# A change to a kernel

A Trainium2 kernel in raw Bass. Each change is traced through the code before it is run; then its result is given, and at the end why.

## The inputs

The reference program's inputs, by name, type and shape:

~~~text
x: float32 [64, 64, 512]
cond_1024: float32 [64, 256]
L0_cond_W3: float32 [256, 512]
L0_cond_b3: float32 [512]
L0_cond_W2: float32 [512, 512]
L0_cond_b2: float32 [512]
L0_ffn_w_up_q: int32 [2048, 512]
L0_ffn_w_up_scale: float32 [2048, 8]
L0_ffn_b_up: float32 [2048]
L0_ffn_w_up_lora_a: float32 [512, 16]
L0_ffn_w_up_lora_b: float32 [16, 2048]
L0_ffn_w_down_q: int32 [512, 2048]
L0_ffn_w_down_scale: float32 [512, 32]
L0_ffn_b_down: float32 [512]
L0_ffn_w_down_lora_a: float32 [2048, 16]
L0_ffn_w_down_lora_b: float32 [16, 512]
~~~

## The kernel

This version passes the check below.

~~~python
from contextlib import ExitStack
import concourse.bass as bass
from concourse import mybir
P = 128
QUAD = 32
BANK = 512
PARTS = 3
ALU = mybir.AluOpType
ACT = mybir.ActivationFunctionType
AXIS_X = mybir.AxisListType.X
F32 = mybir.dt.float32
F32R = mybir.dt.float32r
I32 = mybir.dt.int32
def adaln_ffn(nc, x, cond, w3, w2, biases, q_up, q_down, narrow, records, out):
    BLOCKS, _, KD, ROWS = x.shape
    KC, BATCH = cond.shape[1], cond.shape[2]
    D = KD * P
    NH = q_up.shape[1]
    SEQ = 64
    PER_BLOCK = ROWS // SEQ
    ZERO_POINT = 7.5
    X2_SLOTS, XM_SLOTS, FULL_SLOTS = 3, 2, 2
    LAG = 2
    HELD = NH - LAG
    EVACS = NH + KD
    CHUNKS = 2 * NH
    Q_GROUPS = [(0, 1), (1, 2), (2, 4), (4, 8), (8, NH)]
    REC_FIRST = 2
    assert ROWS == BANK and BLOCKS >= 3 and KD == 4
    with ExitStack() as ctx:
        base = (nc.sbuf_base + 63) // 64 * 64
        size = {}
        place = {}
        at = base
        for name, count in [
            ("w_up_hi", NH * D), ("w_up_lo", NH * D), ("w_down_hi", NH * D), ("w_down_lo", NH * D),
            ("w2_hi", KD * D), ("w2_lo", KD * D), ("x_in", KD * ROWS), ("res", KD * ROWS),
            ("xm_hi", XM_SLOTS * ROWS), ("xm_lo", XM_SLOTS * ROWS), ("x1_hi", KD * ROWS), ("x1_lo", KD * ROWS),
            ("x2_hi", X2_SLOTS * ROWS), ("x2_lo", X2_SLOTS * ROWS), ("full", FULL_SLOTS * ROWS),
            ("gate", KD * BATCH), ("sums", KD * PER_BLOCK), ("biases", biases.shape[1]), ("narrow", 3 * D),
        ]:
            place[name] = at
            at += (4 * count + 31) // 32 * 32
        ctx.enter_context(nc.sbuf_tensor("arena", [P, (at - nc.sbuf_base + 3) // 4 + 8], F32))
        def sb(name, shape, dt, over=None, skip=0):
            return nc.alloc_sbuf_tensor_at(name, shape, dt, offset=place[over or name] + skip)
        w_up_hi = sb("w_up_hi", [P, NH, KD, P], F32R)
        w_up_lo = sb("w_up_lo", [P, NH, KD, P], F32R)
        w_down_hi = sb("w_down_hi", [P, NH, D], F32R)
        w_down_lo = sb("w_down_lo", [P, NH, D], F32R)
        w2_hi = sb("w2_hi", [P, KD, D], F32R)
        w2_lo = sb("w2_lo", [P, KD, D], F32R)
        x_in = sb("x_in", [P, KD, ROWS], F32)
        res = sb("res", [P, KD, ROWS], F32)
        xm_hi = sb("xm_hi", [P, XM_SLOTS, ROWS], F32R)
        xm_lo = sb("xm_lo", [P, XM_SLOTS, ROWS], F32R)
        x1_hi = sb("x1_hi", [P, KD, ROWS], F32R)
        x1_lo = sb("x1_lo", [P, KD, ROWS], F32R)
        x2_hi = sb("x2_hi", [P, X2_SLOTS, ROWS], F32R)
        x2_lo = sb("x2_lo", [P, X2_SLOTS, ROWS], F32R)
        full = sb("full", [P, FULL_SLOTS, ROWS], F32)
        gate = sb("gate", [P, KD, BATCH], F32)
        sums = sb("sums", [P, KD, PER_BLOCK], F32)
        bias = sb("biases", [P, biases.shape[1]], F32)
        b_up, b_down = bias[:, 0:NH], bias[:, NH:NH + KD]
        b2, b3 = bias[:, NH + KD:NH + 2 * KD], bias[:, NH + 2 * KD:NH + 3 * KD]
        narrow_r = sb("narrow", [P, 3, D], F32R)
        scale_down, lora_up, lora_down = narrow_r[:, 0, :], narrow_r[:, 1, :], narrow_r[:, 2, :]
        codes_up = sb("codes_up", [P, NH, D], I32, over="w_up_lo")
        codes_down = sb("codes_down", [P, NH, D], I32, over="w_down_lo")
        REC = 3 * P
        REC_SKIP = 4 * NH * (D - REC)
        raw_narrow = sb("raw_narrow", [P, 4, D], F32, over="w_up_hi")
        raw_records = sb("raw_records", [P, NH, REC], F32, over="w_up_hi", skip=REC_SKIP)
        record = sb("record", [P, NH, REC], F32R, over="w_down_hi", skip=REC_SKIP)
        raw_w2 = sb("raw_w2", [P, KD, D], F32, over="w_down_hi")
        assert 4 * 4 * D <= REC_SKIP
        weight = sb("weight", [P, 2, D], F32, over="res")
        expand_up = sb("expand_up", [P, D], F32R, over="res", skip=2 * 4 * D)
        raw_w3 = sb("raw_w3", [P, KC, D], F32, over="x2_hi")
        raw_cond = sb("raw_cond", [P, KC, BATCH], F32, over="x2_lo")
        acc = [ctx.enter_context(nc.psum_tensor(f"acc{m}", [P, BANK], F32)) for m in range(KD)]
        up_ps = [ctx.enter_context(nc.psum_tensor(f"up_ps{m}", [P, BANK], F32)) for m in range(2)]
        scale_ps = ctx.enter_context(nc.psum_tensor("scale_ps", [P, BANK], F32))
        lora_ps = ctx.enter_context(nc.psum_tensor("lora_ps", [P, BANK], F32))
        w2_ps = [up_ps[0], up_ps[1], scale_ps, lora_ps]
        def sem(name):
            return ctx.enter_context(nc.semaphore(name))
        cond_loaded, bias_loaded, narrow_loaded = sem("cond_loaded"), sem("bias_loaded"), sem("narrow_loaded")
        w2_loaded = [sem(f"w2_loaded{k}") for k in range(KD)]
        record_loaded = [sem(f"record_loaded{g}") for g in range(2)]
        codes_loaded = [sem(f"codes_loaded{g}") for g in range(len(Q_GROUPS))]
        x_loaded = [sem(f"x_loaded{k}") for k in range(KD)]
        res_loaded, out_stored = sem("res_loaded"), sem("out_stored")
        w2_cast, w2_split = sem("w2_cast"), sem("w2_split")
        narrow_cast, narrow_split = sem("narrow_cast"), sem("narrow_split")
        record_cast, record_split = sem("record_cast"), sem("record_split")
        gate_ready, gate_done = sem("gate_ready"), sem("gate_done")
        scale_ready, lora_ready = sem("scale_ready"), sem("lora_ready")
        dequant_done, weight_full, weight_hi, weight_ready = (
            sem("dequant_done"), sem("weight_full"), sem("weight_hi"), sem("weight_ready"))
        summed, shifted, modulated = sem("summed"), sem("shifted"), sem("modulated")
        xm_hi_done, xm_split = sem("xm_hi_done"), sem("xm_split")
        w2_step_done = sem("w2_step_done")
        product_ready, relu_done, act_hi_done, act_split = (
            sem("product_ready"), sem("relu_done"), sem("act_hi_done"), sem("act_split"))
        down_done = sem("down_done")
        acc_done, out_ready = sem("acc_done"), sem("out_ready")
        def before(block):
            return KD + EVACS * block
        block = ctx.enter_context(nc.Block())
        @block.sync
        def _(sp):
            def load_x(b):
                for k in range(KD):
                    sp.dma_start(x_in[:, k, :], x[b, :, k, :]).then_inc(x_loaded[k], 16)
            def load_res(b):
                sp.dma_start(res[:], x[b]).then_inc(res_loaded, 16)
            def store(b):
                for m in range(KD):
                    sp.wait_ge(out_ready, b * KD + m + 1)
                    sp.dma_start(out[b, :, m, :], res[:, m, :]).then_inc(out_stored, 16)
            sp.dma_start(x_in[:, 0, :], x[0, :, 0, :]).then_inc(x_loaded[0], 16)
            sp.dma_start(raw_w2[:, 0, :], w2[:, 0, :]).then_inc(w2_loaded[0], 16)
            for k in range(1, KD):
                sp.dma_start(x_in[:, k, :], x[0, :, k, :]).then_inc(x_loaded[k], 16)
                sp.dma_start(raw_w2[:, k, :], w2[:, k, :]).then_inc(w2_loaded[k], 16)
            sp.dma_start(raw_narrow[:], narrow[:]).then_inc(narrow_loaded, 16)
            for g, (a, b) in enumerate([(0, REC_FIRST), (REC_FIRST, NH)]):
                sp.dma_start(raw_records[:, a:b, :], records[:, a:b, :]).then_inc(record_loaded[g], 16)
                if g == 0:
                    sp.dma_start(codes_up[:, 0:1, :], q_up[:, 0:1, :]).then_inc(codes_loaded[0], 16)
                    sp.dma_start(codes_down[:, 0:1, :], q_down[:, 0:1, :]).then_inc(codes_loaded[0], 16)
            for g, (a, b) in enumerate(Q_GROUPS):
                if g > 0:
                    sp.dma_start(codes_up[:, a:b, :], q_up[:, a:b, :]).then_inc(codes_loaded[g], 16)
                    sp.dma_start(codes_down[:, a:b, :], q_down[:, a:b, :]).then_inc(codes_loaded[g], 16)
            sp.wait_ge(xm_split, KD)
            load_x(1)
            sp.wait_ge(weight_ready, CHUNKS)
            load_res(0)
            store(0)
            with sp.Fori(1, BLOCKS - 1) as b:
                sp.wait_ge(xm_split, b * KD + KD)
                load_x(b + 1)
                sp.wait_ge(out_stored, b * (16 * KD))
                load_res(b)
                store(b)
            sp.wait_ge(out_stored, (BLOCKS - 1) * (16 * KD))
            load_res(BLOCKS - 1)
            store(BLOCKS - 1)
            sp.wait_ge(out_stored, BLOCKS * 16 * KD)
        @block.scalar
        def _(act):
            def relu_tile(source, bias_col, n, ahead):
                act.wait_ge(product_ready, n + 1)
                if not (isinstance(n, int) and n < FULL_SLOTS):
                    act.wait_ge(act_split, n - FULL_SLOTS + 1)
                act.activation(full[:, ahead % FULL_SLOTS, :], source, ACT.Relu, bias=bias_col).then_inc(relu_done, 1)
            def weight_high(c):
                j = c // 2
                dest = w_up_hi[:, j].rearrange("p k h -> p (k h)") if c % 2 == 0 else w_down_hi[:, j, :]
                act.wait_ge(weight_full, c + 1)
                act.copy(dest, weight[:, c % 2, :]).then_inc(weight_hi, 1)
            act.dma_start(raw_cond[:], cond[:]).then_inc(cond_loaded, 16)
            act.dma_start(raw_w3[:], w3[:]).then_inc(cond_loaded, 16)
            act.dma_start(bias[:], biases[:]).then_inc(bias_loaded, 16)
            act.wait_ge(bias_loaded, 16)
            for m in range(KD):
                act.wait_ge(gate_ready, m + 1)
                act.activation(gate[:, m, :], w2_ps[m][:, 0:BATCH], ACT.Relu, bias=b3[:, m:m + 1]).then_inc(gate_done, 1)
            for k in range(KD):
                act.wait_ge(w2_loaded[k], 16)
                act.copy(w2_hi[:, k, :], raw_w2[:, k, :]).then_inc(w2_cast, 1)
            act.wait_ge(narrow_loaded, 16)
            act.copy(expand_up[:], raw_narrow[:, 0, :]).then_inc(narrow_cast, 1)
            act.copy(narrow_r[:], raw_narrow[:, 1:4, :]).then_inc(narrow_cast, 1)
            for g, (a, b) in enumerate([(0, REC_FIRST), (REC_FIRST, NH)]):
                act.wait_ge(record_loaded[g], 16)
                act.copy(record[:, a:b, :], raw_records[:, a:b, :]).then_inc(record_cast, 1)
            weight_high(0)
            for m in range(KD):
                relu_tile(acc[m][:], b2[:, m:m + 1], m, m)
            weight_high(1)
            weight_high(2)
            def body(b, first, last):
                for j in range(NH):
                    relu_tile(up_ps[j % 2][:], b_up[:, j:j + 1], b * EVACS + (KD + j), j)
                    if first:
                        for c in (2 * j + 3, 2 * j + 4):
                            if c < CHUNKS:
                                weight_high(c)
                if not last:
                    for m in range(KD):
                        relu_tile(w2_ps[m][:], b2[:, m:m + 1], b * EVACS + (KD + NH + m), m)
            body(0, True, False)
            with act.Fori(1, BLOCKS - 1) as b:
                body(b, False, False)
            body(BLOCKS - 1, False, True)
        @block.gpsimd
        def _(pool):
            for k in range(KD):
                pool.wait_ge(w2_cast, k + 1)
                pool.tensor_tensor(w2_lo[:, k, :], raw_w2[:, k, :], w2_hi[:, k, :].bitcast(F32),
                                   ALU.subtract).then_inc(w2_split, 1)
            def split_records(g, a, b):
                pool.wait_ge(record_cast, g + 1)
                dest = record[2 * QUAD:P, a:b, P:REC]
                pool.tensor_tensor(dest, raw_records[2 * QUAD:P, a:b, P:REC], dest.bitcast(F32),
                                   ALU.subtract).then_inc(record_split, 1)
            pool.wait_ge(w2_split, KD)
            split_records(0, 0, REC_FIRST)
            pool.wait_ge(narrow_cast, 2)
            pool.tensor_tensor(scale_down[2 * QUAD:P, :], raw_narrow[2 * QUAD:P, 1, :],
                               scale_down[2 * QUAD:P, :].bitcast(F32), ALU.subtract).then_inc(record_split, 1)
            split_records(1, REC_FIRST, NH)
        @block.vector
        def _(dve):
            def modulate(k, b):
                tile = x_in[:, k, :].rearrange("p (b n) -> p b n", n=SEQ)
                dve.wait_ge(x_loaded[k], b * 16 + 16)
                dve.tensor_reduce(sums[:, k, :], tile, AXIS_X, ALU.add).then_inc(summed, 1)
                dve.wait_ge(summed, b * KD + (k + 1))
                dve.scalar_tensor_tensor(out=tile, in0=tile, scalar=float(SEQ),
                                         in1=sums[:, k, :].unsqueeze(2).to_broadcast([P, PER_BLOCK, SEQ]),
                                         op0=ALU.mult, op1=ALU.add).then_inc(shifted, 1)
                dve.wait_ge(shifted, b * KD + (k + 1))
                if isinstance(b, int) and b == 0:
                    dve.wait_ge(gate_done, KD)
                g = gate[:, k, bass.ds(b * PER_BLOCK, PER_BLOCK)]
                dve.tensor_tensor(tile, tile, g.unsqueeze(2).to_broadcast([P, PER_BLOCK, SEQ]),
                                  ALU.mult).then_inc(modulated, 1)
            def split_xm(k, b):
                s = k % XM_SLOTS
                dve.wait_ge(modulated, b * KD + (k + 1))
                if k >= XM_SLOTS:
                    dve.wait_ge(w2_step_done, b * (KD - XM_SLOTS) + (k - XM_SLOTS + 1))
                dve.tensor_copy(xm_hi[:, s, :], x_in[:, k, :]).then_inc(xm_hi_done, 1)
                dve.wait_ge(xm_hi_done, b * KD + (k + 1))
                dve.tensor_tensor(xm_lo[:, s, :], x_in[:, k, :], xm_hi[:, s, :].bitcast(F32),
                                  ALU.subtract).then_inc(xm_split, 1)
            def split_act(hi, lo, n, slot):
                source = full[:, slot % FULL_SLOTS, :]
                dve.wait_ge(relu_done, n + 1)
                dve.tensor_copy(hi, source).then_inc(act_hi_done, 1)
                dve.wait_ge(act_hi_done, n + 1)
                dve.tensor_tensor(lo, source, hi.bitcast(F32), ALU.subtract).then_inc(act_split, 1)
            def dequantize(c):
                j, whole = c // 2, weight[:, c % 2, :]
                codes = (codes_up, codes_down)[c % 2][:, j, :]
                group = next(g for g, (a, b) in enumerate(Q_GROUPS) if a <= j < b)
                if c % 2 == 0 and j == Q_GROUPS[group][0]:
                    dve.wait_ge(codes_loaded[group], 32)
                dve.wait_ge(scale_ready, c + 1)
                if c >= 2:
                    dve.wait_ge(weight_ready, c - 1)
                dve.scalar_tensor_tensor(out=whole, in0=codes, scalar=-ZERO_POINT, in1=scale_ps[:],
                                         op0=ALU.add, op1=ALU.mult).then_inc(dequant_done, 1)
                dve.wait_ge(dequant_done, c + 1)
                dve.wait_ge(lora_ready, c + 1)
                dve.tensor_tensor(whole, whole, lora_ps[:], ALU.add).then_inc(weight_full, 1)
            def weight_low(c):
                j = c // 2
                pair = ((w_up_hi, w_up_lo) if c % 2 == 0 else (w_down_hi, w_down_lo))
                hi, lo = (w[:, j].rearrange("p k h -> p (k h)") if c % 2 == 0 else w[:, j, :] for w in pair)
                dve.wait_ge(weight_hi, c + 1)
                dve.tensor_tensor(lo, weight[:, c % 2, :], hi.bitcast(F32), ALU.subtract).then_inc(weight_ready, 1)
            def split_narrow():
                dve.wait_ge(narrow_cast, 2)
                for q in (1, 3):
                    rows = slice(q * QUAD, (q + 1) * QUAD)
                    dve.tensor_tensor(narrow_r[rows, 1:3, :], raw_narrow[rows, 2:4, :],
                                      narrow_r[rows, 1:3, :].bitcast(F32), ALU.subtract).then_inc(narrow_split, 1)
            for k in range(KD):
                modulate(k, 0)
                split_xm(k, 0)
            split_narrow()
            dequantize(0)
            for m in range(KD):
                split_act(x1_hi[:, m, :], x1_lo[:, m, :], m, m)
                if m == 0:
                    weight_low(0)
            dequantize(1)
            dequantize(2)
            weight_low(1)
            def body(b, first, last):
                for j in range(NH):
                    s = j % X2_SLOTS
                    if j >= X2_SLOTS:
                        dve.wait_ge(down_done, b * (NH - 1) + (j - X2_SLOTS + 1))
                    split_act(x2_hi[:, s, :], x2_lo[:, s, :], b * EVACS + (KD + j), j)
                    if first:
                        for c in (2 * j + 3, 2 * j + 4):
                            if c < CHUNKS:
                                dequantize(c)
                            if c - 1 < CHUNKS:
                                weight_low(c - 1)
                    if not last:
                        if 4 <= j < 4 + 2 * KD and j % 2 == 0:
                            modulate((j - 4) // 2, b + 1)
                        if NH - 4 <= j < NH - 4 + XM_SLOTS:
                            split_xm(j - (NH - 4), b + 1)
                if not last:
                    for k in range(XM_SLOTS, KD):
                        split_xm(k, b + 1)
                    for m in range(KD):
                        split_act(x1_hi[:, m, :], x1_lo[:, m, :], b * EVACS + (KD + NH + m), m)
                dve.wait_ge(res_loaded, b * 16 + 16)
                for m in range(KD):
                    dve.wait_ge(acc_done, b * KD + (m + 1))
                    dve.scalar_tensor_tensor(out=res[:, m, :], in0=acc[m][:], scalar=b_down[:, m:m + 1],
                                             in1=res[:, m, :], op0=ALU.add, op1=ALU.add).then_inc(out_ready, 1)
            body(0, True, False)
            with dve.Fori(1, BLOCKS - 1) as b:
                body(b, False, False)
            body(BLOCKS - 1, False, True)
        @block.tensor
        def _(pe):
            def three_passes(dest, w_hi, w_lo, a_hi, a_lo, start, stop):
                pe.matmul(dest, w_hi, a_hi, start=start, stop=False)
                pe.matmul(dest, w_hi, a_lo, start=False, stop=False)
                return pe.matmul(dest, w_lo, a_hi, start=False, stop=stop)
            def w2_step(k, b, banks):
                s = k % XM_SLOTS
                pe.wait_ge(xm_split, b * KD + (k + 1))
                for m in range(KD):
                    cols = slice(m * P, (m + 1) * P)
                    mm = three_passes(banks[m][:], w2_hi[:, k, cols], w2_lo[:, k, cols], xm_hi[:, s, :], xm_lo[:, s, :],
                                      k == 0, k == KD - 1)
                    if k == KD - 1:
                        mm.then_inc(product_ready, 1)
                if k < KD - XM_SLOTS:
                    mm.then_inc(w2_step_done, 1)
            def expand(c):
                j = c // 2
                rows, scale_up, wide = (record[:, j, i * P:(i + 1) * P] for i in range(3))
                if c >= 1:
                    pe.wait_ge(dequant_done, c)
                if c % 2 == 0:
                    for k in range(KD):
                        cols = slice(k * P, (k + 1) * P)
                        mm = pe.matmul(scale_ps[:, cols], expand_up[:, cols], scale_up, start=True, stop=True)
                else:
                    mm = pe.matmul(scale_ps[:], rows, scale_down, start=True, stop=True)
                mm.then_inc(scale_ready, 1)
                if c >= 1:
                    pe.wait_ge(weight_full, c)
                if c % 2 == 0:
                    for k in range(KD):
                        cols = slice(k * P, (k + 1) * P)
                        mm = pe.matmul(lora_ps[:, cols], lora_up[:, cols], wide, start=True, stop=True)
                else:
                    mm = pe.matmul(lora_ps[:], wide, lora_down, start=True, stop=True)
                mm.then_inc(lora_ready, 1)
            def up(j, b, first):
                if j == 0:
                    pe.wait_ge(act_split, b * EVACS + KD)
                if j >= 2:
                    pe.wait_ge(relu_done, b * EVACS + (KD + j - 1))
                if first:
                    pe.wait_ge(weight_ready, 2 * j + 1)
                for k in range(KD):
                    mm = three_passes(up_ps[j % 2][:], w_up_hi[:, j, k, :], w_up_lo[:, j, k, :],
                                      x1_hi[:, k, :], x1_lo[:, k, :], k == 0, k == KD - 1)
                mm.then_inc(product_ready, 1)
            def down(j, b, first):
                s = j % X2_SLOTS
                pe.wait_ge(act_split, b * EVACS + (KD + j + 1))
                if first:
                    pe.wait_ge(weight_ready, 2 * j + 2)
                for m in range(KD):
                    if j == 0 and not first:
                        pe.wait_ge(out_ready, b * KD + (m + 1 - KD))
                    cols = slice(m * P, (m + 1) * P)
                    mm = three_passes(acc[m][:], w_down_hi[:, j, cols], w_down_lo[:, j, cols],
                                      x2_hi[:, s, :], x2_lo[:, s, :], j == 0, j == NH - 1)
                    if j == NH - 1:
                        mm.then_inc(acc_done, 1)
                if j < NH - 1:
                    mm.then_inc(down_done, 1)
            def body(b, first, last):
                for j in range(NH):
                    up(j, b, first)
                    if first and 2 * j + 3 < CHUNKS:
                        expand(2 * j + 3)
                    if j >= LAG:
                        down(j - LAG, b, first)
                    if first and 2 * j + 4 < CHUNKS:
                        expand(2 * j + 4)
                if not last:
                    pe.wait_ge(relu_done, b * EVACS + (KD + NH))
                    for k in range(KD):
                        w2_step(k, b + 1, w2_ps)
                for j in range(HELD, NH):
                    down(j, b, first)
            pe.wait_ge(cond_loaded, 32)
            for m in range(KD):
                for k in range(KC):
                    mm = pe.matmul(w2_ps[m][:, 0:BATCH], raw_w3[:, k, m * P:(m + 1) * P], raw_cond[:, k, :],
                                   start=(k == 0), stop=(k == KC - 1))
                mm.then_inc(gate_ready, 1)
            for k in range(KD):
                pe.wait_ge(w2_split, k + 1)
                w2_step(k, 0, acc)
                if k == KD - 2:
                    pe.wait_ge(gate_done, KD)
                    pe.wait_ge(record_split, 2)
                    pe.wait_ge(narrow_split, 2)
                    expand(0)
            expand(1)
            expand(2)
            pe.wait_ge(record_split, 3)
            body(0, True, False)
            with pe.Fori(1, BLOCKS - 1) as b:
                body(b, False, False)
            body(BLOCKS - 1, False, True)
def kernel(**inputs):
    import numpy as np
    import concourse.bacc as bacc
    from concourse.bass_utils import run_bass_kernel_spmd
    a = {k.replace("L0_", ""): np.asarray(v) for k, v in inputs.items()}
    batch, seq, d = a["x"].shape
    hidden = a["ffn_w_up_q"].shape[0]
    kd, nh, nk = d // P, hidden // P, a["cond_W3"].shape[0] // P
    blocks = batch * seq // BANK
    rank = a["ffn_w_up_lora_a"].shape[1]
    group = hidden // a["ffn_w_down_scale"].shape[1]
    def tiles(w):
        return w.reshape(-1, P, w.shape[1]).transpose(1, 0, 2)
    def column(b):
        return b.reshape(-1, P).T
    def by_quadrant(w, quadrants, first):
        out = np.zeros((P, w.shape[1]), np.float32)
        for q in quadrants:
            out[q * QUAD + first:q * QUAD + first + w.shape[0]] = w
        return out
    every, high_low = range(4), (0, 2)
    feature_group = np.arange(hidden) // group
    expander = by_quadrant((np.arange(QUAD)[:, None] == feature_group[None, :]).astype(np.float32), high_low, 0)
    scale_up = by_quadrant(a["ffn_w_up_scale"].T, high_low, 0)
    wide = by_quadrant(a["ffn_w_up_lora_b"], every, 0)
    for q in every:
        wide[q * QUAD + rank:q * QUAD + 2 * rank] = a["ffn_w_down_lora_a"].T
    records = np.stack([w.reshape(P, nh, P) for w in (expander, scale_up, wide)], 2).reshape(P, nh, 3 * P)
    narrow = np.stack([expander[:, :d], by_quadrant(a["ffn_w_down_scale"].T, high_low, 0),
                       by_quadrant(a["ffn_w_up_lora_a"].T, every, 0),
                       by_quadrant(a["ffn_w_down_lora_b"], every, rank)], 1)
    arrays = {
        "x": a["x"].reshape(blocks, BANK, kd, P).transpose(0, 3, 2, 1),
        "cond": tiles(a["cond_1024"].T),
        "w3": tiles(a["cond_W3"]),
        "w2": tiles(a["cond_W2"]),
        "biases": np.concatenate([column(a[n]) for n in ("ffn_b_up", "ffn_b_down", "cond_b2", "cond_b3")], 1),
        "q_up": a["ffn_w_up_q"].reshape(nh, P, kd, P).transpose(3, 0, 2, 1).reshape(P, nh, d),
        "q_down": a["ffn_w_down_q"].reshape(d, nh, P).transpose(2, 1, 0),
        "narrow": narrow,
        "records": records,
    }
    nc = bacc.Bacc("TRN2", target_bir_lowering=False, num_devices=1)
    sent, args = {}, []
    for name, value in arrays.items():
        value = np.ascontiguousarray(value)
        sent[f"in_{name}"] = value
        args.append(nc.dram_tensor(f"in_{name}", value.shape, mybir.dt.from_np(value.dtype), kind="ExternalInput").ap())
    shape = (blocks, P, kd, BANK)
    args.append(nc.dram_tensor("out", shape, F32, kind="ExternalOutput").ap())
    adaln_ffn(nc, *args)
    got = run_bass_kernel_spmd(nc, [sent], core_ids=[0]).results[0]["out"]
    return np.ascontiguousarray(got.reshape(shape).transpose(0, 3, 2, 1)).reshape(batch, seq, d)
~~~

## The check

Each version is built for the chip and then run in the instruction-level simulator with its race detector on. The run must end, and the outputs must be finite and agree with the reference within bounds. A version can fail by a data race, a semaphore race, a deadlock, NaN or inf, wrong values, a read of memory that it has not written, or a refusal by the build. The simulator fills memory that was never written with NaN and refuses most reads of bytes that still belong to an earlier tile.

## Change 1, to the kernel above

~~~diff
--- before.py
+++ after.py
@@ -23,10 +23,26 @@
     LAG = 2
     HELD = NH - LAG
     EVACS = NH + KD
-    CHUNKS = 2 * NH
-    Q_GROUPS = [(0, 1), (1, 2), (2, 4), (4, 8), (8, NH)]
-    REC_FIRST = 2
-    assert ROWS == BANK and BLOCKS >= 3 and KD == 4
+    GROUPS = [(0, 2), (2, 4), (4, 8), (8, 12), (12, NH)]
+    ONE, PAIR, DOWN = range(3)
+    pairs = [(PAIR, t, half) for t in range(2, NH, 2) for half in range(2)]
+    downs = [(DOWN, t) for t in range(NH)]
+    CHUNKS = [(ONE, 0), (ONE, 1)] + pairs[:2]
+    for n in range(NH):
+        CHUNKS += downs[n:n + 1] + pairs[n + 2:n + 3]
+    UP_NEEDS = [1 + max(e for e, c in enumerate(CHUNKS) if c[0] != DOWN and c[1] == (t if t < 2 else t - t % 2))
+                for t in range(NH)]
+    DOWN_NEEDS = [1 + CHUNKS.index((DOWN, t)) for t in range(NH)]
+    PRODUCTS = []
+    for t in range(NH):
+        PRODUCTS += [("up", t)] + [("down", t - LAG)] * (t >= LAG)
+    AHEAD = 3
+    MADE_AFTER = [[e for e in ([AHEAD + i] if i < 1 else [AHEAD + 1, AHEAD + 2] if i == 1 else [AHEAD + 1 + i])
+                   if e < len(CHUNKS)] for i in range(len(PRODUCTS))]
+    assert ROWS == BANK and BLOCKS >= 3 and KD == 4 and sum(map(len, MADE_AFTER)) == len(CHUNKS) - AHEAD
+    def records_needed(e):
+        last = CHUNKS[e][1] + (CHUNKS[e][0] == PAIR)
+        return next(g for g, (a, b) in enumerate(GROUPS) if a <= last < b) + 1
     with ExitStack() as ctx:
         base = (nc.sbuf_base + 63) // 64 * 64
         size = {}
@@ -65,7 +81,7 @@
         b_up, b_down = bias[:, 0:NH], bias[:, NH:NH + KD]
         b2, b3 = bias[:, NH + KD:NH + 2 * KD], bias[:, NH + 2 * KD:NH + 3 * KD]
         narrow_r = sb("narrow", [P, 3, D], F32R)
-        scale_down, lora_up, lora_down = narrow_r[:, 0, :], narrow_r[:, 1, :], narrow_r[:, 2, :]
+        lora_up, scale_down, lora_down = narrow_r[:, 0, :], narrow_r[:, 1, :], narrow_r[:, 2, :]
         codes_up = sb("codes_up", [P, NH, D], I32, over="w_up_lo")
         codes_down = sb("codes_down", [P, NH, D], I32, over="w_down_lo")
         REC = 3 * P
@@ -88,14 +104,16 @@
             return ctx.enter_context(nc.semaphore(name))
         cond_loaded, bias_loaded, narrow_loaded = sem("cond_loaded"), sem("bias_loaded"), sem("narrow_loaded")
         w2_loaded = [sem(f"w2_loaded{k}") for k in range(KD)]
-        record_loaded = [sem(f"record_loaded{g}") for g in range(2)]
-        codes_loaded = [sem(f"codes_loaded{g}") for g in range(len(Q_GROUPS))]
+        record_loaded = [sem(f"record_loaded{g}") for g in range(len(GROUPS))]
+        codes_loaded = [sem(f"codes_loaded{g}") for g in range(len(GROUPS))]
         x_loaded = [sem(f"x_loaded{k}") for k in range(KD)]
         res_loaded, out_stored = sem("res_loaded"), sem("out_stored")
         w2_cast, w2_split = sem("w2_cast"), sem("w2_split")
-        narrow_cast, narrow_split = sem("narrow_cast"), sem("narrow_split")
+        narrow_cast, lora_up_split, lora_down_split, scale_down_split = (
+            sem("narrow_cast"), sem("lora_up_split"), sem("lora_down_split"), sem("scale_down_split"))
         record_cast, record_split = sem("record_cast"), sem("record_split")
         gate_ready, gate_done = sem("gate_ready"), sem("gate_done")
+        table_loaded = sem("table_loaded")
         scale_ready, lora_ready = sem("scale_ready"), sem("lora_ready")
         dequant_done, weight_full, weight_hi, weight_ready = (
             sem("dequant_done"), sem("weight_full"), sem("weight_hi"), sem("weight_ready"))
@@ -108,6 +126,19 @@
         acc_done, out_ready = sem("acc_done"), sem("out_ready")
         def before(block):
             return KD + EVACS * block
+        codes_up4 = codes_up[:].rearrange("p t (k h) -> p t k h", h=P)
+        def part_of(e, up_weights, down_weights):
+            form, t = CHUNKS[e][:2]
+            if form == DOWN:
+                return down_weights[:, t, :]
+            if form == ONE:
+                return up_weights[:, t].rearrange("p k h -> p (k h)")
+            half = CHUNKS[e][2]
+            return up_weights[:, t:t + 2, 2 * half:2 * half + 2, :].rearrange("p t k h -> p t (k h)")
+        def like(e, bank):
+            return bank[:].rearrange("p (t c) -> p t c", t=2) if CHUNKS[e][0] == PAIR else bank[:]
+        def scratch(e):
+            return like(e, weight[:, e % 2, :])
         block = ctx.enter_context(nc.Block())
         @block.sync
         def _(sp):
@@ -120,24 +151,28 @@
                 for m in range(KD):
                     sp.wait_ge(out_ready, b * KD + m + 1)
                     sp.dma_start(out[b, :, m, :], res[:, m, :]).then_inc(out_stored, 16)
-            sp.dma_start(x_in[:, 0, :], x[0, :, 0, :]).then_inc(x_loaded[0], 16)
-            sp.dma_start(raw_w2[:, 0, :], w2[:, 0, :]).then_inc(w2_loaded[0], 16)
-            for k in range(1, KD):
+            def load_group(g):
+                a, b = GROUPS[g]
+                sp.dma_start(raw_records[:, a:b, :], records[:, a:b, :]).then_inc(record_loaded[g], 16)
+            def load_codes(g):
+                a, b = GROUPS[g]
+                sp.dma_start(codes_up[:, a:b, :], q_up[:, a:b, :]).then_inc(codes_loaded[g], 16)
+                sp.dma_start(codes_down[:, a:b, :], q_down[:, a:b, :]).then_inc(codes_loaded[g], 16)
+            sp.dma_start(raw_w3[:], w3[:]).then_inc(cond_loaded, 16)
+            for k in range(KD):
                 sp.dma_start(x_in[:, k, :], x[0, :, k, :]).then_inc(x_loaded[k], 16)
-                sp.dma_start(raw_w2[:, k, :], w2[:, k, :]).then_inc(w2_loaded[k], 16)
+                if k < KD - 1:
+                    sp.dma_start(raw_w2[:, k, :], w2[:, k, :]).then_inc(w2_loaded[k], 16)
             sp.dma_start(raw_narrow[:], narrow[:]).then_inc(narrow_loaded, 16)
-            for g, (a, b) in enumerate([(0, REC_FIRST), (REC_FIRST, NH)]):
-                sp.dma_start(raw_records[:, a:b, :], records[:, a:b, :]).then_inc(record_loaded[g], 16)
-                if g == 0:
-                    sp.dma_start(codes_up[:, 0:1, :], q_up[:, 0:1, :]).then_inc(codes_loaded[0], 16)
-                    sp.dma_start(codes_down[:, 0:1, :], q_down[:, 0:1, :]).then_inc(codes_loaded[0], 16)
-            for g, (a, b) in enumerate(Q_GROUPS):
-                if g > 0:
-                    sp.dma_start(codes_up[:, a:b, :], q_up[:, a:b, :]).then_inc(codes_loaded[g], 16)
-                    sp.dma_start(codes_down[:, a:b, :], q_down[:, a:b, :]).then_inc(codes_loaded[g], 16)
+            load_group(0)
+            sp.dma_start(raw_w2[:, KD - 1, :], w2[:, KD - 1, :]).then_inc(w2_loaded[KD - 1], 16)
+            load_codes(0)
+            for g in range(1, len(GROUPS)):
+                load_group(g)
+                load_codes(g)
             sp.wait_ge(xm_split, KD)
             load_x(1)
-            sp.wait_ge(weight_ready, CHUNKS)
+            sp.wait_ge(weight_ready, len(CHUNKS))
             load_res(0)
             store(0)
             with sp.Fori(1, BLOCKS - 1) as b:
@@ -157,39 +192,48 @@
                 if not (isinstance(n, int) and n < FULL_SLOTS):
                     act.wait_ge(act_split, n - FULL_SLOTS + 1)
                 act.activation(full[:, ahead % FULL_SLOTS, :], source, ACT.Relu, bias=bias_col).then_inc(relu_done, 1)
-            def weight_high(c):
-                j = c // 2
-                dest = w_up_hi[:, j].rearrange("p k h -> p (k h)") if c % 2 == 0 else w_down_hi[:, j, :]
-                act.wait_ge(weight_full, c + 1)
-                act.copy(dest, weight[:, c % 2, :]).then_inc(weight_hi, 1)
+            def weight_high(e):
+                act.wait_ge(weight_full, e + 1)
+                act.copy(part_of(e, w_up_hi, w_down_hi), scratch(e)).then_inc(weight_hi, 1)
+            def cast_records(g):
+                a, b = GROUPS[g]
+                act.wait_ge(record_loaded[g], 16)
+                act.copy(record[:, a:b, :], raw_records[:, a:b, :]).then_inc(record_cast, 1)
+            act.dma_start(bias[:], biases[:]).then_inc(bias_loaded, 16)
             act.dma_start(raw_cond[:], cond[:]).then_inc(cond_loaded, 16)
-            act.dma_start(raw_w3[:], w3[:]).then_inc(cond_loaded, 16)
-            act.dma_start(bias[:], biases[:]).then_inc(bias_loaded, 16)
             act.wait_ge(bias_loaded, 16)
-            for m in range(KD):
-                act.wait_ge(gate_ready, m + 1)
-                act.activation(gate[:, m, :], w2_ps[m][:, 0:BATCH], ACT.Relu, bias=b3[:, m:m + 1]).then_inc(gate_done, 1)
+            act.activation(sums[:, 0, 0:KD], b3, ACT.Relu).then_inc(table_loaded, 1)
+            act.wait_ge(gate_ready, 1)
+            act.activation(gate[:, 0, :], w2_ps[0][:, 0:BATCH], ACT.Relu, bias=b3[:, 0:1]).then_inc(gate_done, 1)
             for k in range(KD):
-                act.wait_ge(w2_loaded[k], 16)
-                act.copy(w2_hi[:, k, :], raw_w2[:, k, :]).then_inc(w2_cast, 1)
+                if k > 0:
+                    act.wait_ge(gate_ready, k + 1)
+                    act.activation(gate[:, k, :], w2_ps[k][:, 0:BATCH], ACT.Relu, bias=b3[:, k:k + 1]).then_inc(gate_done, 1)
+                if k < KD - 1:
+                    act.wait_ge(w2_loaded[k], 16)
+                    act.copy(w2_hi[:, k, :], raw_w2[:, k, :]).then_inc(w2_cast, 1)
             act.wait_ge(narrow_loaded, 16)
             act.copy(expand_up[:], raw_narrow[:, 0, :]).then_inc(narrow_cast, 1)
-            act.copy(narrow_r[:], raw_narrow[:, 1:4, :]).then_inc(narrow_cast, 1)
-            for g, (a, b) in enumerate([(0, REC_FIRST), (REC_FIRST, NH)]):
-                act.wait_ge(record_loaded[g], 16)
-                act.copy(record[:, a:b, :], raw_records[:, a:b, :]).then_inc(record_cast, 1)
+            act.copy(lora_up, raw_narrow[:, 1, :]).then_inc(narrow_cast, 1)
+            cast_records(0)
+            act.wait_ge(w2_loaded[KD - 1], 16)
+            act.copy(w2_hi[:, KD - 1, :], raw_w2[:, KD - 1, :]).then_inc(w2_cast, 1)
+            act.copy(narrow_r[:, 1:3, :], raw_narrow[:, 2:4, :]).then_inc(narrow_cast, 1)
+            cast_records(1)
             weight_high(0)
             for m in range(KD):
                 relu_tile(acc[m][:], b2[:, m:m + 1], m, m)
             weight_high(1)
             weight_high(2)
             def body(b, first, last):
-                for j in range(NH):
-                    relu_tile(up_ps[j % 2][:], b_up[:, j:j + 1], b * EVACS + (KD + j), j)
+                for i, (kind, j) in enumerate(PRODUCTS):
+                    if kind == "up":
+                        relu_tile(up_ps[j % 2][:], b_up[:, j:j + 1], b * EVACS + (KD + j), j)
                     if first:
-                        for c in (2 * j + 3, 2 * j + 4):
-                            if c < CHUNKS:
-                                weight_high(c)
+                        for e in MADE_AFTER[i]:
+                            weight_high(e)
+                        if i in (0, 3, 6):
+                            cast_records(2 + i // 3)
                 if not last:
                     for m in range(KD):
                         relu_tile(w2_ps[m][:], b2[:, m:m + 1], b * EVACS + (KD + NH + m), m)
@@ -199,21 +243,34 @@
             body(BLOCKS - 1, False, True)
         @block.gpsimd
         def _(pool):
-            for k in range(KD):
+            def low_of_w2(k):
                 pool.wait_ge(w2_cast, k + 1)
                 pool.tensor_tensor(w2_lo[:, k, :], raw_w2[:, k, :], w2_hi[:, k, :].bitcast(F32),
                                    ALU.subtract).then_inc(w2_split, 1)
-            def split_records(g, a, b):
+            def low_of_records(g):
+                a, b = GROUPS[g]
+                dest = record[2 * QUAD:P, a:b, P:REC]
                 pool.wait_ge(record_cast, g + 1)
-                dest = record[2 * QUAD:P, a:b, P:REC]
                 pool.tensor_tensor(dest, raw_records[2 * QUAD:P, a:b, P:REC], dest.bitcast(F32),
                                    ALU.subtract).then_inc(record_split, 1)
+            for k in range(KD - 1):
+                low_of_w2(k)
+            pool.wait_ge(w2_split, KD - 1)
+            low_of_records(0)
+            pool.wait_ge(record_split, 1)
+            low_of_w2(KD - 1)
             pool.wait_ge(w2_split, KD)
-            split_records(0, 0, REC_FIRST)
-            pool.wait_ge(narrow_cast, 2)
-            pool.tensor_tensor(scale_down[2 * QUAD:P, :], raw_narrow[2 * QUAD:P, 1, :],
-                               scale_down[2 * QUAD:P, :].bitcast(F32), ALU.subtract).then_inc(record_split, 1)
-            split_records(1, REC_FIRST, NH)
+            pool.wait_ge(narrow_cast, 3)
+            pool.tensor_tensor(scale_down[2 * QUAD:P, :], raw_narrow[2 * QUAD:P, 2, :],
+                               scale_down[2 * QUAD:P, :].bitcast(F32), ALU.subtract).then_inc(scale_down_split, 1)
+            pool.wait_ge(scale_down_split, 1)
+            for n, q in enumerate((1, 3)):
+                rows = slice(q * QUAD, (q + 1) * QUAD)
+                pool.tensor_tensor(lora_down[rows, :], raw_narrow[rows, 3, :], lora_down[rows, :].bitcast(F32),
+                                   ALU.subtract).then_inc(lora_down_split, 1)
+                pool.wait_ge(lora_down_split, n + 1)
+            for g in range(1, len(GROUPS)):
+                low_of_records(g)
         @block.vector
         def _(dve):
             def modulate(k, b):
@@ -226,7 +283,7 @@
                                          op0=ALU.mult, op1=ALU.add).then_inc(shifted, 1)
                 dve.wait_ge(shifted, b * KD + (k + 1))
                 if isinstance(b, int) and b == 0:
-                    dve.wait_ge(gate_done, KD)
+                    dve.wait_ge(gate_done, k + 1)
                 g = gate[:, k, bass.ds(b * PER_BLOCK, PER_BLOCK)]
                 dve.tensor_tensor(tile, tile, g.unsqueeze(2).to_broadcast([P, PER_BLOCK, SEQ]),
                                   ALU.mult).then_inc(modulated, 1)
@@ -245,56 +302,56 @@
                 dve.tensor_copy(hi, source).then_inc(act_hi_done, 1)
                 dve.wait_ge(act_hi_done, n + 1)
                 dve.tensor_tensor(lo, source, hi.bitcast(F32), ALU.subtract).then_inc(act_split, 1)
-            def dequantize(c):
-                j, whole = c // 2, weight[:, c % 2, :]
-                codes = (codes_up, codes_down)[c % 2][:, j, :]
-                group = next(g for g, (a, b) in enumerate(Q_GROUPS) if a <= j < b)
-                if c % 2 == 0 and j == Q_GROUPS[group][0]:
+            def dequantize(e):
+                group = records_needed(e) - 1
+                if e == 0 or group != records_needed(e - 1) - 1:
                     dve.wait_ge(codes_loaded[group], 32)
-                dve.wait_ge(scale_ready, c + 1)
-                if c >= 2:
-                    dve.wait_ge(weight_ready, c - 1)
-                dve.scalar_tensor_tensor(out=whole, in0=codes, scalar=-ZERO_POINT, in1=scale_ps[:],
-                                         op0=ALU.add, op1=ALU.mult).then_inc(dequant_done, 1)
-                dve.wait_ge(dequant_done, c + 1)
-                dve.wait_ge(lora_ready, c + 1)
-                dve.tensor_tensor(whole, whole, lora_ps[:], ALU.add).then_inc(weight_full, 1)
-            def weight_low(c):
-                j = c // 2
-                pair = ((w_up_hi, w_up_lo) if c % 2 == 0 else (w_down_hi, w_down_lo))
-                hi, lo = (w[:, j].rearrange("p k h -> p (k h)") if c % 2 == 0 else w[:, j, :] for w in pair)
-                dve.wait_ge(weight_hi, c + 1)
-                dve.tensor_tensor(lo, weight[:, c % 2, :], hi.bitcast(F32), ALU.subtract).then_inc(weight_ready, 1)
-            def split_narrow():
-                dve.wait_ge(narrow_cast, 2)
-                for q in (1, 3):
-                    rows = slice(q * QUAD, (q + 1) * QUAD)
-                    dve.tensor_tensor(narrow_r[rows, 1:3, :], raw_narrow[rows, 2:4, :],
-                                      narrow_r[rows, 1:3, :].bitcast(F32), ALU.subtract).then_inc(narrow_split, 1)
+                dve.wait_ge(scale_ready, e + 1)
+                if e >= 2:
+                    dve.wait_ge(weight_ready, e - 1)
+                dve.scalar_tensor_tensor(out=scratch(e), in0=part_of(e, codes_up4, codes_down), scalar=-ZERO_POINT,
+                                         in1=like(e, scale_ps), op0=ALU.add, op1=ALU.mult).then_inc(dequant_done, 1)
+                dve.wait_ge(dequant_done, e + 1)
+                dve.wait_ge(lora_ready, e + 1)
+                dve.tensor_tensor(scratch(e), scratch(e), like(e, lora_ps), ALU.add).then_inc(weight_full, 1)
+            def weight_low(e):
+                dve.wait_ge(weight_hi, e + 1)
+                dve.tensor_tensor(part_of(e, w_up_lo, w_down_lo), scratch(e),
+                                  part_of(e, w_up_hi, w_down_hi).bitcast(F32), ALU.subtract).then_inc(weight_ready, 1)
+            dve.wait_ge(table_loaded, 1)
             for k in range(KD):
                 modulate(k, 0)
                 split_xm(k, 0)
-            split_narrow()
+            dve.wait_ge(narrow_cast, 2)
+            for q in (1, 3):
+                rows = slice(q * QUAD, (q + 1) * QUAD)
+                dve.tensor_tensor(lora_up[rows, :], raw_narrow[rows, 1, :], lora_up[rows, :].bitcast(F32),
+                                  ALU.subtract).then_inc(lora_up_split, 1)
             dequantize(0)
             for m in range(KD):
                 split_act(x1_hi[:, m, :], x1_lo[:, m, :], m, m)
                 if m == 0:
                     weight_low(0)
-            dequantize(1)
-            dequantize(2)
-            weight_low(1)
+            for e in range(1, AHEAD):
+                dequantize(e)
+                weight_low(e)
             def body(b, first, last):
-                for j in range(NH):
+                for i, (kind, j) in enumerate(PRODUCTS):
+                    made = MADE_AFTER[i] if first else []
+                    for e in made:
+                        dequantize(e)
+                        if e != made[-1]:
+                            weight_low(e)
+                    if kind == "down":
+                        for e in made[-1:]:
+                            weight_low(e)
+                        continue
                     s = j % X2_SLOTS
                     if j >= X2_SLOTS:
                         dve.wait_ge(down_done, b * (NH - 1) + (j - X2_SLOTS + 1))
                     split_act(x2_hi[:, s, :], x2_lo[:, s, :], b * EVACS + (KD + j), j)
-                    if first:
-                        for c in (2 * j + 3, 2 * j + 4):
-                            if c < CHUNKS:
-                                dequantize(c)
-                            if c - 1 < CHUNKS:
-                                weight_low(c - 1)
+                    for e in made[-1:]:
+                        weight_low(e)
                     if not last:
                         if 4 <= j < 4 + 2 * KD and j % 2 == 0:
                             modulate((j - 4) // 2, b + 1)
@@ -331,34 +388,36 @@
                         mm.then_inc(product_ready, 1)
                 if k < KD - XM_SLOTS:
                     mm.then_inc(w2_step_done, 1)
-            def expand(c):
-                j = c // 2
-                rows, scale_up, wide = (record[:, j, i * P:(i + 1) * P] for i in range(3))
-                if c >= 1:
-                    pe.wait_ge(dequant_done, c)
-                if c % 2 == 0:
-                    for k in range(KD):
-                        cols = slice(k * P, (k + 1) * P)
-                        mm = pe.matmul(scale_ps[:, cols], expand_up[:, cols], scale_up, start=True, stop=True)
-                else:
-                    mm = pe.matmul(scale_ps[:], rows, scale_down, start=True, stop=True)
-                mm.then_inc(scale_ready, 1)
-                if c >= 1:
-                    pe.wait_ge(weight_full, c)
-                if c % 2 == 0:
-                    for k in range(KD):
-                        cols = slice(k * P, (k + 1) * P)
-                        mm = pe.matmul(lora_ps[:, cols], lora_up[:, cols], wide, start=True, stop=True)
-                else:
-                    mm = pe.matmul(lora_ps[:], wide, lora_down, start=True, stop=True)
-                mm.then_inc(lora_ready, 1)
+            def expand(e):
+                form, t = CHUNKS[e][:2]
+                if e == 0 or records_needed(e) > records_needed(e - 1):
+                    pe.wait_ge(record_split, records_needed(e))
+                if CHUNKS[e] == (DOWN, 0):
+                    pe.wait_ge(scale_down_split, 1)
+                    pe.wait_ge(lora_down_split, 2)
+                count = 1 + (form == PAIR)
+                rows = record[:, t, 0:P]
+                scale_up, wide = (record[:, t:t + count, i * P:(i + 1) * P] for i in (1, 2))
+                for bank, still, moving, still_down, moving_down, freed, made in (
+                        (scale_ps, expand_up, scale_up, rows, scale_down, dequant_done, scale_ready),
+                        (lora_ps, lora_up, wide, record[:, t, 2 * P:3 * P], lora_down, weight_full, lora_ready)):
+                    if e >= 1:
+                        pe.wait_ge(freed, e)
+                    if form == DOWN:
+                        mm = pe.matmul(bank[:], still_down, moving_down, start=True, stop=True)
+                    else:
+                        ks = range(KD) if form == ONE else range(2 * CHUNKS[e][2], 2 * CHUNKS[e][2] + 2)
+                        dest = bank[:].rearrange("p (t k h) -> p t k h", t=count, h=P)
+                        for n, k in enumerate(ks):
+                            mm = pe.matmul(dest[:, :, n, :], still[:, k * P:(k + 1) * P], moving, start=True, stop=True)
+                    mm.then_inc(made, 1)
             def up(j, b, first):
                 if j == 0:
                     pe.wait_ge(act_split, b * EVACS + KD)
                 if j >= 2:
                     pe.wait_ge(relu_done, b * EVACS + (KD + j - 1))
                 if first:
-                    pe.wait_ge(weight_ready, 2 * j + 1)
+                    pe.wait_ge(weight_ready, UP_NEEDS[j])
                 for k in range(KD):
                     mm = three_passes(up_ps[j % 2][:], w_up_hi[:, j, k, :], w_up_lo[:, j, k, :],
                                       x1_hi[:, k, :], x1_lo[:, k, :], k == 0, k == KD - 1)
@@ -367,7 +426,7 @@
                 s = j % X2_SLOTS
                 pe.wait_ge(act_split, b * EVACS + (KD + j + 1))
                 if first:
-                    pe.wait_ge(weight_ready, 2 * j + 2)
+                    pe.wait_ge(weight_ready, DOWN_NEEDS[j])
                 for m in range(KD):
                     if j == 0 and not first:
                         pe.wait_ge(out_ready, b * KD + (m + 1 - KD))
@@ -379,14 +438,10 @@
                 if j < NH - 1:
                     mm.then_inc(down_done, 1)
             def body(b, first, last):
-                for j in range(NH):
-                    up(j, b, first)
-                    if first and 2 * j + 3 < CHUNKS:
-                        expand(2 * j + 3)
-                    if j >= LAG:
-                        down(j - LAG, b, first)
-                    if first and 2 * j + 4 < CHUNKS:
-                        expand(2 * j + 4)
+                for i, (kind, j) in enumerate(PRODUCTS):
+                    (up if kind == "up" else down)(j, b, first)
+                    for e in MADE_AFTER[i] if first else []:
+                        expand(e)
                 if not last:
                     pe.wait_ge(relu_done, b * EVACS + (KD + NH))
                     for k in range(KD):
@@ -404,12 +459,10 @@
                 w2_step(k, 0, acc)
                 if k == KD - 2:
                     pe.wait_ge(gate_done, KD)
-                    pe.wait_ge(record_split, 2)
-                    pe.wait_ge(narrow_split, 2)
+                    pe.wait_ge(lora_up_split, 2)
                     expand(0)
             expand(1)
             expand(2)
-            pe.wait_ge(record_split, 3)
             body(0, True, False)
             with pe.Fori(1, BLOCKS - 1) as b:
                 body(b, False, False)
@@ -442,8 +495,8 @@
     for q in every:
         wide[q * QUAD + rank:q * QUAD + 2 * rank] = a["ffn_w_down_lora_a"].T
     records = np.stack([w.reshape(P, nh, P) for w in (expander, scale_up, wide)], 2).reshape(P, nh, 3 * P)
-    narrow = np.stack([expander[:, :d], by_quadrant(a["ffn_w_down_scale"].T, high_low, 0),
-                       by_quadrant(a["ffn_w_up_lora_a"].T, every, 0),
+    narrow = np.stack([expander[:, :d], by_quadrant(a["ffn_w_up_lora_a"].T, every, 0),
+                       by_quadrant(a["ffn_w_down_scale"].T, high_low, 0),
                        by_quadrant(a["ffn_w_down_lora_b"], every, rank)], 1)
     arrays = {
         "x": a["x"].reshape(blocks, BANK, kd, P).transpose(0, 3, 2, 1),
~~~

### Trace

1. The diff, in order.
- Constants: `GROUPS`, `CHUNKS` (a list), `UP_NEEDS`, `DOWN_NEEDS`, `PRODUCTS`, `MADE_AFTER`, `records_needed`.
- `narrow_r` rows are reordered to lora_up, scale_down, lora_down. The host `narrow` follows.
- Semaphores: five `record_loaded`, three split semaphores, `table_loaded`.
- Helpers `part_of`, `like`, `scratch`.
- SP: new load order. `raw_w3` moves here.
- ACT: a Relu into `sums`, gates interleaved with w2 casts, later record casts, `weight_high(e)`.
- Pool: takes over the scale_down and lora_down splits.
- DVE: dequantize now precedes `split_act`.
- PE: `expand` gains pair chunks and new waits.

2. Sizes. `4 * 4 * D <= REC_SKIP` with D=512 gives 8192 <= 512*NH, so NH is at least 16. The trace takes NH=16. CHUNKS: 0 ONE0, 1 ONE1, 2 and 3 PAIR2, 4 DOWN0, 5 PAIR(4,0), 6 DOWN1, 7 PAIR(4,1), 8 DOWN2, 9 PAIR(6,0), ..., 27 PAIR(14,1), 28-31 DOWN12-15. That is 32. MADE_AFTER is [3], [4,5], [6], ..., [31] at i=27, then empty: 29 = 32-3, so the assert holds. PRODUCTS has 30 entries.

3. Coverage and shape. PAIR(t,half) views `weights[:, t:t+2, 2*half:2*half+2, :]` as [128,2,256]. The bank is (t k h) with t=2, k=2, h=128, and `dest[:, :, n, :]` is [128,2,128], matched by `record[:, t:t+2, ...]`. n=0,1 maps to k=2*half+n, the same order as the weight view. ONE gives [128,1,128] four times. Each output lies in one 2 KiB bank. Each `start=True` clears bits for the bank, but no product accumulates, and by the Trainium skill's PSUM page the data stays.

4. Do `raw_narrow` rows die too early? Row r covers `w_up_hi` tile r. Chunk 0 overwrites row 0, read only by ACT's earlier copy. Chunk 1 overwrites row 1, read by DVE. PE waited `lora_up_split` 2 before chunk 0. Chunk 2 is the sharp one: `weight_high(2)` overwrites halves of rows 2 and 3, which Pool reads, while the explicit waits on `scale_down_split` and `lora_down_split` stand only at DOWN0, chunk 4. But `records_needed(2)` is 2, so `expand(2)` waits `record_split` 2. Pool issues `low_of_records(1)` only after `pool.wait_ge(scale_down_split, 1)` and `pool.wait_ge(lora_down_split, n + 1)` for both n. The chain through `lora_ready` and `weight_full` reaches ACT, so the reads are over.

5. Do `raw_records` die too early? Record t sits at 8192+1536t, tile j at 2048j. The tiles of chunk 5 (4,5) cover records 0-2; it needs group 2, and the wait for `record_split` 3 covers 0-7. The tiles of chunk 9 (6,7) cover records 2-5, same wait. Chunk 13 (tiles 8,9) covers 5-7, and waits 4. The tiles of chunk 17 cover 8-10, all within the groups of wait 4. The tiles of chunk 21 cover 10-13 and it waits 5. Chunk 25 covers 13-15. The wait fires only when the need rises over the previous chunk: at 13 it is 4 against 3 for DOWN4, at 5 it is 3 against 1. A drop needs no wait, since the count only grows.

6. Cast `record` lies under `w_down_hi` at the same offsets. DOWN j (j>=4) overwrites records below 4(j-3)/3: j=4 gives 0,1; j=13 gives 12,13; j=14 gives 13,14; j=15 gives 14,15. None exceeds j. The last use of record t is DOWN t, since PAIR14 ends at chunk 27, before DOWN14 at 30. `weight_full` follows `lora_ready` of that chunk, so PE is finished with those records. `raw_w2` under tiles 0-3 is first hit at chunk 4. Pool had waited `w2_split` KD before `record_split` could reach 2.

7. Codes. The low part of a chunk overwrites just the codes that its own dequantize read. Groups start on even t, so a pair stays within one group. `dequantize(4)` goes back to group 0 and waits 32 on its own semaphore, which two DMAs of 16 fill completely.

8. Scratch slot e%2: `dequantize(e)` waits `weight_ready` e-1, so chunk e-2 has been read by ACT and DVE. PE waits for the banks with `dequant_done` e and `weight_full` e. `res` waits for 32 chunks, after the last use of scratch and `expand_up`.

9. Deadlock, prelude. ACT does gate0, w2 cast 0, gate1, cast 1, and so on; the gate matmuls need only `cond_loaded` 32, one 16 from each queue. DVE's tile k waits `gate_done` k+1. `expand(0)` needs record group 0, cast before w2 cast 3. Pool lows w2 0-2, records 0, then w2 3. PE runs steps 0-2, `expand(0)`, step 3. No cycle.

10. Deadlock, i=0. PE does up0 and `expand(3)` with `dequant_done` 3 and `weight_full` 3 from the prelude. DVE dequantizes 3 with `weight_ready` 2 met, then splits activation 0, then low 3. ACT does relu 0, high 3, `cast_records(2)`. At i=1 PE does up1, expand 4, then expand 5 waiting `record_split` 3, whose cast was issued at i=0. DVE does dequantize 4, low 4, dequantize 5, split 1, low 5. ACT's relu 1 needs `act_split` 4, already reached, then high 4 and 5. Dequantizing before the split is harmless: its expansion needs no relu beyond the older ones.

11. Middle: i=6 is up4, needing chunk 7, whose low part was made at i=3. In general, up t at 2t-2 needs chunk 2t-1 for even t, made at 2t-5. down t at 2t+3 needs chunk 2t+4, made at 2t. At i=9 chunk 13 needs cast 3, issued at i=3; at i=17 chunk 21 needs cast 4, issued at i=6. `down_done` for j at 2j-2 needs down(j-3) at 2j-3. Last: down13 at i=29 needs chunk 29, made at i=25, and 14, 15 are held. No cycle appears.

12. Is the extra Relu into `sums` racing? DVE waits `table_loaded` 1 before its first reduction writes `sums`. Its input `b3` follows `bias_loaded` 16. The default bias is not printed; nothing shown makes it illegal.

13. Values. Host rows are expander, lora_up, scale_down, lora_down. ACT copies raw 1 to lora_up and raw 2:4 to `narrow_r[:, 1:3]`. Pool uses raw 2 for scale_down and raw 3 for lora_down; DVE uses raw 1. The row ranges 64-127 and quadrants 1, 3 are as before. Each DVE subtraction has both inputs in one quadrant. Pool touches only SBUF.

14. Forecast. No fault was found on any schedule. The riskiest new access is `weight_high(2)` over `raw_narrow` rows 2 and 3, closed by `pe.wait_ge(record_split, records_needed(e))` at e=2 together with Pool's waits before `low_of_records(1)`. A build objection to the new views or to the bias default is a small residue.

Verdict before the run: it passes the check (chance of passing: 88 in 100).

### Result

The version passed the check.

## Why change 1 passed

A near version deadlocked:

~~~text
DeadlockException: Deadlock detected!
simulate(): machine quiescent with 9 timeline(s) still parked — deadlock:
  Core 0: PL waits for ACT, ACT waits for DVE, DVE waits for PE, PE waits for PL.
  The program has branches, so an instruction said to be still to come may never run.
  Core 0: PL is stuck at I-556 (TensorTensor, kernel.py:254): record_cast (Sem129) is 2 and must be >= 3. ACT I-264 (TensorCopy, kernel.py:201) would add 1, but comes 4 instructions after I-257, where ACT is stuck; 2 more instructions would add to it.
[cut]
~~~

From that version to this one:

~~~diff
--- before.py
+++ after.py
@@ -233,6 +233,6 @@
                         for e in MADE_AFTER[i]:
                             weight_high(e)
-                        if i in (2, 4, 6):
-                            cast_records(2 + (i - 2) // 2)
+                        if i in (0, 3, 6):
+                            cast_records(2 + i // 3)
                 if not last:
                     for m in range(KD):
~~~

The tightest place is the records for chunk 5. With NH = 16, `CHUNKS[5]` is the pair at tile 4, so `records_needed(5)` is 3 and PE's `expand(5)`, issued after product i = 1, waits for `record_split` 3. Pool raises that only after `record_cast` 3, which ACT raises in `cast_records(2)`. ACT's queue at i = 1 also holds `weight_high(5)`, which waits for `weight_full` 6, and DVE can give that only after PE's `expand(5)`. So the cast must stand before `weight_high(5)` on ACT. `if i in (0, 3, 6): cast_records(2 + i // 3)` puts it after `weight_high(3)` at i = 0.

The near version issued it at i = 2, behind `weight_high(5)`. Its message gives the ring: PL waits for ACT, ACT for DVE, DVE for PE, PE for PL. It shows `record_cast` at 2 where 3 is needed, with ACT's copy I-264 four instructions behind the place where ACT is stuck. Two more instructions would add to the semaphore, which fits groups 3 and 4, so I-264 is the cast of group 2. I-257 is likely `weight_high(5)`. The rule comes from the code and the message: an increment behind a wait on the same queue cannot help to meet that wait.

Groups 3 and 4 are cast at i = 3 and i = 6, before chunks 13 and 21 need them at i = 9 and i = 17.

On a chip. No chip run of this version is shown, and a pass in the simulator leaves that open.

The trace in hindsight. The forecast was right. Step 10 decided it: "whose cast was issued at i=0". It named the wait and the early cast, though not that `weight_high(5)` on ACT would close a ring if the cast came later.

Step 11 is false at its edges. "In general, up t at 2t-2 needs chunk 2t-1 for even t, made at 2t-5" fails for t = 2: chunk 3 is made at i = 0, not -1. "down t at 2t+3 needs chunk 2t+4, made at 2t" fails for t = 0, where chunk 4 is made at i = 1, and from t = 13, where chunk 29 is made at i = 25. The first formula also fails for t = 0, where up 0 stands at i = 0 and needs chunk 0, made in the prelude. All still come before their use.

Step 1 says that Pool "takes over the scale_down and lora_down splits". Only lora_down is new to Pool: the kernel before the change already split `scale_down` there. The verdict does not rest on this.

The pass settles step 14's doubt about the views and the bias default for the build and simulator.

To carry over. When shared preparation is spread through a loop over several in-order queues, find the first item that needs each group and check that the group's cast precedes, on its own queue, every wait that depends on that item.
